# A change to a kernel

A Trainium2 kernel in raw Bass. Each change is traced through the code before it is run; then its result is given, and at the end why.

## The inputs

The reference program's inputs, by name, type and shape:

~~~text
x: float32 [3125, 256]
src: int32 [50000]
dst: int32 [50000]
L0_gnn_W: float32 [256, 256]
L0_gnn_att_src: float32 [4, 64]
L0_gnn_att_dst: float32 [4, 64]
L0_gnn_bias: float32 [256]
L0_mix_Wqkv: float32 [768, 256]
L0_mix_bqkv: float32 [768]
L0_mix_Wproj: float32 [256, 256]
L0_mix_bproj: float32 [256]
L0_mix_temperature: float32 [1, 8, 1, 1]
L0_ffn_Wg: float32 [8, 256]
L0_ffn_bg: float32 [8]
L0_ffn_W1: float32 [8, 1024, 256]
L0_ffn_b1: float32 [8, 1024]
L0_ffn_W2: float32 [8, 256, 1024]
L0_ffn_b2: float32 [8, 256]
~~~

## The kernel

This version passes the check below. Parts that the changes do not touch are left out, as marked.

~~~python
from contextlib import ExitStack, contextmanager
import concourse.bass as bass
from concourse import mybir
F32 = mybir.dt.float32
# ... lines 5 to 10 stand in the diff
ds = bass.ds
P = 128
N = 3125
D = 256
E = 50000
GH, GD = 4, 64
MH, MD = 8, 32
NE, HID = 8, 1024
NT = -(-N // P)
TAIL = N - (NT - 1) * P
NP = NT * P
KD = D // P
HC = HID // P
AH = 2 * GH
HROW = D + GH
# ... lines 26 to 29 left out
BW = NP // NB
EP = 392
EPAD = EP * P
GE = 256
# ... lines 34 to 41 left out
PAD_DST = 4096
BIG = 1e30
TOPK = 2
JB = 4
XR = D + 2
NJ = (TOPK * N + NE * (P - 1)) // P
# ... lines 48 to 54 left out
        self.eng, self.sem, self.n, self.i, self.per, self.k = eng, sem, 0, None, 0, 0
# ... lines 56 to 73 left out
def skewed(loop, n, w, parts):
    far = max(lag for _, lag in parts)
    def turn(i, q):
        for part, lag in parts:
            d = (q - lag) // w
            if isinstance(i, int):
                t = i * w + q - lag
                if 0 <= t < n:
                    part(t, t % w, t // w)
            else:
                part(i * w + (q - lag), (q - lag) % w, i + d if d else i)
    first, end = -(-(far + w) // w), n // w
    for i in range(first):
        for q in range(w):
            turn(i, q)
    with loop(first, end) as i:
        for q in range(w):
            turn(i, q)
    for i in range(end, -(-(n + far) // w)):
        for q in range(w):
            turn(i, q)
def gps_layer(nc, x, src, dst, wcat, wgt, att_src, att_dst, gbias, bqkv, wpt, bproj, temp,
# ... lines 96 to 99 left out
    def sem(name):
        return ctx.enter_context(nc.semaphore(name))
    def dram(name, shape, dt=F32):
        return nc.dram_tensor(name, shape, dt, kind="Internal").ap()
    def ap(t, off, pairs):
        return bass.AP(t.tensor, t.offset + off, pairs)
    def rows(t, n, w, off=0):
        return ap(t, off, [[0, n], [1, w]])
    with ctx:
        XW = 6
        XC = -(-NT // XW)
        LW = 5
# ... lines 112 to 118 stand in the diff
        dl_d = dram("dl_d", [NSP, GE], BF16)
        xs_d = dram("xs_d", [NJ * P, XR])
        sum_d = dram("sum_d", [NP + P, D])
        AW = 32000
        GW = 4000
# ... lines 124 to 126 left out
        identf = sb("identf", [P, P])
# ... lines 128 to 131 left out
        iota_f = sb("iota_f", [P, P])
        iota_p = sb("iota_p", [P, 1])
        nas = sb("nas", [P, NT, AH])
        d3 = sb("d3", [P, NT * GH * 3], BF16)
        small = sb("small", [P, 740])
        A = arena[:, :]
        G = arena[:, AW:AW + GW]
        C = acc[:, :]
        S = small[:, :]
        def view(base, off, words, pat=None, **kw):
            v = base[:, off:off + words]
            return v.rearrange(pat, **kw) if pat else v
# ... lines 144 to 146 left out
        STK = 2 * NT * D + KD * NP
        stack = view(A, STK, MH * NP // 2).bitcast(BF16).rearrange("p (h n) -> p h n", h=MH)
        XB = 4
        xn = [view(A, STK + u * D, D) for u in range(XB)]
        xT = view(A, 2 * NT * D, KD * NP, "p (k n) -> p k n", k=KD)
# ... lines 152 to 158 left out
        SPW = 800
        SPC = NP // SPW
# ... lines 161 to 183 left out
        pair16 = sb("pair16", [3 * MD, MD], BF16)
# ... lines 185 to 196 stand in the diff
        att_s = view(G, 512, KD * AH, "p (k n) -> p k n", k=KD)
        stats = view(G, 600, NT * 6, "p (t s) -> p t s", s=6)
        mv = view(G, 760, NT * 2, "p (t s) -> p t s", s=2)
        rstd = view(G, 820, NT)
        ssq = [view(G, 860 + u * 16, 16) for u in range(2)]
# ... lines 202 to 208 stand in the diff
        mx5 = view(C, 4 * EP, EP * (GH + 1), "p (e h) -> p e h", h=GH + 1)
        fwd = view(C, 9 * EP, EP * GH, "p (e h) -> p e h", h=GH)
# ... lines 211 to 213 left out
        sl_src = view(C, 4 * EP, 2 * GE, "p (u w) -> p u w", u=2).bitcast(I32)
        sl_dst = view(C, 4 * EP + 2 * GE, 2 * GE, "p (u w) -> p u w", u=2).bitcast(I32)
# ... lines 216 to 220 left out
        dsc_i = view(tables, 0, EP).bitcast(I32)
# ... lines 222 to 252 left out
        QO = STK + XB * D
        pd0 = view(A, QO, NQC * P)
        pd1 = view(A, QO + 512, NQC * P)
# ... lines 256 to 262 stand in the diff
        pn = [sb(f"pn{c}", [P, MD]) for c in range(NQC)]
        pn16 = sb("pn16", [P, MD])
        ps = ctx.enter_context(nc.psum_tensor("ps", [P, 8, 512], F32))
# ... lines 266 to 268 left out
        RQ = NB * KD
# ... lines 270 to 282 stand in the diff
        s_xt = sem("xn_transposed")
        s_nsp = sem("node_scores_product")
        s_nas = sem("node_scores")
# ... lines 286 to 297 stand in the diff
        s_kx = sem("k_extended")
# ... lines 299 to 309 stand in the diff
        s_z = sem("pair_sums")
# ... lines 311 to 321 left out
        s_mo = sem("mix_projected")
# ... lines 323 to 331 stand in the diff
        s_mxd = sem("maxima_stored")
        s_edst = sem("padded_edges_stored")
        s_off = sem("tile_offsets_counted")
        s_offp = sem("tile_offsets_summed")
        s_slot = sem("slot_tables_ready")
        s_slg = sem("slot_rows_gathered")
# ... lines 338 to 352 left out
        s_agg = sem("messages_summed")
# ... lines 354 to 364 stand in the diff
        s_shf = sem("shifts_ready")
# ... lines 366 to 368 left out
        s_gs = sem("gate_scores")
# ... lines 370 to 379 stand in the diff
        s_fx = [sem(f"expert_tokens{u}") for u in range(JB)]
# ... lines 381 to 387 left out
        s_tok = sem("token_rows_ready")
# ... lines 389 to 396 stand in the diff
        s_pairT = sem("pair_matrices_transposed")
# ... lines 398 to 410 left out
        gs_i = word(2).bitcast(I32)
        chv = word(12, pat="p (q h) -> p q h", h=GH)
        cin = word(12, pat="p (q h) -> p q h", h=GH)
        iota_e, cnt_e, ntl, endj, basej = (word(NE) for _ in range(5))
        nti = word(NE).bitcast(I32)
        ej, ejc = word(1), word(1)
# ... lines 417 to 429 left out
        NH = NT * GH
        has, mlog, slog, mtop, den, f1, f2 = (tail(NH, "p (t h) -> p t h", h=GH) for _ in range(7))
        dlog = tail(2 * NH, "p (w t h) -> p w t h", w=2, h=GH)
        dexp = tail(2 * NH, "p (w t h) -> p w t h", w=2, h=GH)
        hall = view(H, 0, NT * D, "p (t c) -> p t c", t=NT)
        stats2 = view(G, 800, NT * 6, "p (t s) -> p t s", s=6)
        NX = NT * NE
# ... lines 437 to 439 left out
        top = tail(NX, "p (t e) -> p t e", e=NE)
# ... lines 441 to 451 left out
        dif2 = sb("dif2", [P, NT, GH])[:, :, :]
        egap = sb("egap", [P, NT])
        eexp = sb("eexp", [P, NT])
# ... lines 455 to 478 left out
        def late(t, lag):
            return not isinstance(t, int) or t >= lag
# ... lines 481 to 490 left out
        def _(sp):
# ... lines 492 to 497 left out
            def load_edges(t, v, done):
                for a, b in ((0, full - full % 16), (full - full % 16, full)):
                    sp.dma_start(v[a:b, :], t[a * EP:b * EP].rearrange("(p e) -> p e", e=EP)).then_inc(done, 16)
                sp.dma_start(v[full:full + 1, 0:E - full * EP],
# ... lines 502 to 524 stand in the diff
# ... lines 525 to 537 left out
            def load_weights(b, u, i):
                if u == 0 and not isinstance(b, int):
                    o = i * PIECE - PIECE
                    sp.dma_start(A[:, ds(o, PIECE)], w12[:, ds(o, PIECE)]).then_inc(s_w1, 16)
            skewed(sp.Fori, NBT, NBUF, [(load_batch, 0), (load_weights, 0)])
            sp.dma_start(A[:, PIECES * PIECE:BO], w12[:, PIECES * PIECE:BO]).then_inc(s_w1, 16)
# ... lines 544 to 550 stand in the diff
            sp.wait_ge(s_att2, LC)
            sp.dma_start(sum_d[0:NP, :].rearrange("(t p) c -> p t c", p=P), res[:, :, :]).then_inc(s_res, 16)
# ... lines 553 to 558 left out
            def load_tokens(j, u, i):
                if late(j, JB):
                    sp.wait_ge(s_fy, 16 * (j - JB + 1))
                sp.dma_start(xf[u], xs_d.rearrange("(t p) c -> t p c", p=P)[ds(j, 1)].rearrange("o p c -> (o p) c"))\
                  .then_inc(s_fx[u], 16)
# ... lines 564 to 571 stand in the diff
# ... lines 572 to 584 left out
            for s in range(3):
# ... lines 586 to 592 left out
# ... lines 593 to 612 stand in the diff
                for u in range(2):
                    pool.indirect_dma_start(sl_max[:, u].rearrange("p w c -> p (w c)"), None, max_d,
                                            bass.IndirectOffsetOnAxis(gs_i[:, u:u + 1], 0)).then_inc(s_slg, 16)
            def gather(b, u, i):
# ... lines 617 to 622 left out
                for k in range(SB * TE):
                    pool.indirect_dma_start(gb[u][:, k, 0:HROW], None, h_d,
                                            bass.IndirectOffsetOnAxis(sidx[u][:, k:k + 1], 0))\
# ... lines 626 to 634 stand in the diff
                pool.tensor_tensor(v, v, res[:, c * LW:(c + 1) * LW, :], ALU.add).then_inc(s_own, 1)
            pool.wait_ge(s_zero, 32)
# ... lines 637 to 656 left out
        def _(act):
            A_ = nc.scalar
            it = [None]
            def turns(n, w, *parts):
                skewed(act.Fori, n, w, parts)
            act.dma_start(wgt_s, wgt).then_inc(s_attd, 16)
            act.wait_ge(s_att, 1)
            for h in range(GH):
                q = GD * (h % 2)
                for w, a in ((0, att_src), (GH, att_dst)):
                    act.dma_start(att_s[q:q + GD, h // 2, w + h:w + h + 1],
# ... lines 668 to 696 stand in the diff
                    act.wait_ge(s_ss, t - 1)
                A_.activation(qksq[u], qk[u], ACT.Square).then_inc(s_sq, 1)
            def norms(t, u, i):
                act.wait_ge(s_ss, t + 1)
# ... lines 701 to 707 stand in the diff
                  .then_inc(s_qtc, 1)
            turns(NT, 2, (q_out, 0))
# ... lines 710 to 717 left out
            def beside(t, u, i):
# ... lines 719 to 723 left out
                A_.copy(kb[u].rearrange("p (h c) -> p h c", c=MD), k)
                A_.copy(vb[u], vv[:, ds(t, 1), :].rearrange("p o c -> p (o c)")).then_inc(s_kb, 1)
# ... lines 726 to 732 stand in the diff
                for part in range(2):
                    m = n - part
                    if 0 <= m < NSP_:
                        g, col = m // SPC, slice(m % SPC * SPW, (m % SPC + 1) * SPW)
                        if part:
                            act.wait_ge(s_rem, m + 1)
                        A_.copy(split[part][:, g, col], rem[m % 2] if part else qT[:, g, col]).then_inc(s_spa, 1)
# ... lines 740 to 746 stand in the diff
# ... lines 747 to 767 left out
            for c in range(LC + 1):
# ... lines 769 to 771 left out
                if c:
                    act.wait_ge(s_shf, c)
                    for t in range((c - 1) * LW, c * LW):
                        A_.activation(xn2[:, t, :], res[:, t, :], ACT.Identity, bias=shift2[:, t:t + 1],
# ... lines 776 to 783 stand in the diff
                if late(j, 2):
                    act.wait_ge(s_f1, 2 * j - 2)
                A_.copy(xfT[u], ps[:, 7 * u, 0:D].rearrange("p (k n) -> p k n", k=KD)).then_inc(s_ftc, 1)
# ... lines 787 to 799 left out
        def _(pe):
            MM, TR = nc.tensor.matmul, nc.tensor.transpose
            def turns(n, w, *parts):
                skewed(pe.Fori, n, w, parts)
# ... lines 804 to 810 left out
            def transpose_x(t, u, i):
                pe.wait_ge(s_xn, t + 1)
                if late(t, XB):
                    pe.wait_ge(s_xtc, t - (XB - 1))
# ... lines 815 to 848 stand in the diff
# ... lines 849 to 861 left out
            for u in range(2):
# ... lines 863 to 869 stand in the diff
# ... lines 870 to 894 left out
            pe.wait_ge(s_kvc, 1)
            for c in range(NQC):
# ... lines 897 to 909 stand in the diff
# ... lines 910 to 1042 left out
            for t in range(NT + 1):
                if t < NT:
# ... lines 1045 to 1055 stand in the diff
            def tokens_T2(j, u, i):
# ... lines 1057 to 1084 left out
        def _(dve):
            V = nc.vector
            st = Steps(dve, v_step)
# ... lines 1088 to 1094 stand in the diff
            V.tensor_scalar(zrow[:, D:D + 1].bitcast(I32), iota_p[:, :], float(NP), None, ALU.add).then_inc(s_zrow, 1)
# ... lines 1096 to 1100 left out
            for c in range(XC):
                a, b = XW * c, min(XW * c + XW, NT)
                dve.wait_ge(s_x[c], 16)
                for t in range(a, b):
                    ins = V.bn_stats(stats[:, t, :], res[:, t, :])
                st(ins)
                for t in range(a, b):
# ... lines 1108 to 1113 stand in the diff
                if late(t, XB):
                    dve.wait_ge(s_xt, t - (XB - 1))
# ... lines 1116 to 1138 left out
            for c in range(NQC):
# ... lines 1140 to 1145 stand in the diff
            st(V.tensor_tensor(res[:, :, :], res[:, :, :], under(bres_s, NT), ALU.add))
            def heads(t, u, i):
                dve.wait_ge(s_prj, t + 1)
# ... lines 1149 to 1165 left out
            def unit(t, u, i):
                V.tensor_tensor(kh[:, ds(t, 1), :].rearrange("p o (h c) -> p (o h) c", c=MD), qk[u][:, MH:2 * MH, :],
                                over(rn[u][:, MH:2 * MH], MD), ALU.mult)
                dve.wait_ge(v_step, marks["factors"])
# ... lines 1170 to 1175 stand in the diff
            dve.wait_ge(s_edst_l, 48)
            st(V.tensor_copy(dsc, dsc_i))
# ... lines 1178 to 1219 left out
            st(V.tensor_tensor(r1, r1, d3v[:, :, :, 1], ALU.subtract))
            st(V.tensor_copy(d3v[:, :, :, 2], r1))
# ... lines 1222 to 1229 stand in the diff
            V.tensor_copy(chv[:, 1, :], ap(dsc, EP - 1, [list(dsc.ap[0]), [0, GH]]))
            V.tensor_copy(chv[:, 2, :], ap(dsc, 0, [list(dsc.ap[0]), [0, GH]]))
# ... lines 1232 to 1254 left out
            for m in range(NSP_ + 1):
# ... lines 1256 to 1261 left out
                if m:
                    l = m - 1
                    g, col = l // SPC, slice(l % SPC * SPW, (l % SPC + 1) * SPW)
# ... lines 1265 to 1267 left out
                if m == SPC:
                    dve.wait_ge(s_cft, 1)
# ... lines 1270 to 1280 stand in the diff
            def edge_stage(r):
                if r == R_ROWS:
                    dve.wait_ge(s_slg, 16 * 4)
                    V.tensor_copy(fsrc, sl_src)
                    for u in range(2):
                        ins = V.tensor_scalar(fdl[:, u, :], sl_dst[:, u, :], tsm[:, u:u + 1], None, ALU.subtract)
                    st(ins)
                    V.tensor_copy(fdlb, fdl).then_inc(s_slf, 1)
                    for u in range(2):
                        n = min(P, NS - u * P)
                        dve.wait_ge(s_slt, u + 1)
                        v = ps[:, 7, :].rearrange("p (w k s) -> p w k s", w=2, k=TE)
# ... lines 1293 to 1302 stand in the diff
# ... lines 1303 to 1314 left out
                if r == R_SCAN + 2:
                    dve.wait_ge(s_tr, 2)
                    V.tensor_copy(cin[:, 0:2, :], ps[:, 7, 3 * P:3 * P + 2 * GH].rearrange("p (q h) -> p q h", q=2))\
# ... lines 1318 to 1324 stand in the diff
                    st(ins)
# ... lines 1326 to 1444 left out
            V.tensor_tensor(dlog[:, 1], f2, mtop, ALU.subtract).then_inc(s_fin, 1)
            dve.wait_ge(s_fine, 1)
            st(V.tensor_tensor(den, eden, dexp[:, 0], ALU.mult))
# ... lines 1448 to 1455 stand in the diff
            dve.wait_ge(s_gw, 32)
            def best(c):
                q = slice(c * LW, (c + 1) * LW)
                dve.wait_ge(s_gs, (c + 1) * LW)
# ... lines 1460 to 1467 left out
            for c in range(LC + 1):
# ... lines 1469 to 1488 left out
# ... lines 1489 to 1495 stand in the diff
            st(ins)
            for k in range(TOPK):
# ... lines 1498 to 1504 stand in the diff
            V.tensor_scalar(xrow[:, :, D].bitcast(I32), tile0[:, 0:NT], iota_p[:, 0:1], None, ALU.add)
            V.tensor_copy(xrow[:, :, D + 1], pr[0][:, :]).then_inc(s_tok, 1)
            dve.wait_ge(s_pre, 1)
            tot = ps[:, 1, 0:NX].rearrange("p (t e) -> p t e", e=NE)
            for e in range(NE):
                ins = V.tensor_tensor_scan(cum[:, :, e], tot[:, :, e], zeros_e[:, 0:NT], 0.0, ALU.add, ALU.add)
# ... lines 1511 to 1521 left out
            V.tensor_scalar(ejc, ej, float(NE - 1), None, ALU.min).then_inc(s_sel, 1)
            for k in range(TOPK):
                st(V.tensor_tensor(mp, msk[k], pos, ALU.mult))
# ... lines 1525 to 1531 stand in the diff
# ... lines 1532 to 1584 left out
~~~

## The check

Each version is built for the chip and then run in the instruction-level simulator with its race detector on. The run must end, and the outputs must be finite and agree with the reference within bounds. A version can fail by a data race, a semaphore race, a deadlock, NaN or inf, wrong values, a read of memory that it has not written, or a refusal by the build. The simulator fills memory that was never written with NaN and refuses most reads of bytes that still belong to an earlier tile.

## Change 1, to the kernel above

~~~diff
--- before.py
+++ after.py
@@ -5,6 +5,7 @@
 I32 = mybir.dt.int32
 U32 = mybir.dt.uint32
 BF16 = mybir.dt.bfloat16
+U8 = mybir.dt.uint8
 ALU = mybir.AluOpType
 ACT = mybir.ActivationFunctionType
 X = mybir.AxisListType.X
@@ -112,7 +113,9 @@
         LC = NT // LW
         assert LC * LW == NT
         h_d = dram("h_d", [NP, HROW])
-        as_d = dram("as_d", [NP, GH])
+        lo_d = dram("lo_d", [EP * P], BF16)
+        hi_d = dram("hi_d", [EP * P], U8)
+        sc_d = dram("sc_d", [P, GH * EP])
         src_d = dram("src_d", [NG, GE], I32)
         dst_d = dram("dst_d", [NG, GE], I32)
         max_d = dram("max_d", [NG, GE * (GH + 1)])
@@ -185,12 +188,14 @@
         w1_s = view(A, 0, NE * KD * HID, "p (e k n) -> p e k n", e=NE, k=KD)
         w2_s = view(A, NE * KD * HID, NE * HC * D, "p (e c n) -> p e c n", e=NE, c=HC)
         wa_off = 0
-        wcat_s = view(C, 0, KD * 1024, "p (k n) -> p k n", k=KD)
-        wacc_s = view(C, 2048, KD * AH, "p (k n) -> p k n", k=KD)
+        HX = D + AH
+        wh_s = view(C, 0, KD * HX, "p (k n) -> p k n", k=KD)
+        wq_s = view(C, KD * HX, KD * 3 * D, "p (k n) -> p k n", k=KD)
         bqk_s = view(C, 2064, 2 * D)
         bv_s = view(C, 2576, D)
         bres_s = view(C, 2832, D)
-        hrow = [view(C, 3600 + u * 264, 264) for u in range(2)]
+        HB = 4
+        hrow = [view(A, 8000 + u * HX, HX) for u in range(HB)]
         qk = [view(C, 4128 + u * 512, 512, "p (h c) -> p h c", c=MD) for u in range(2)]
         qksq = [view(C, 5152 + u * 512, 512, "p (h c) -> p h c", c=MD) for u in range(2)]
         wgt_s = view(G, 0, KD * D, "p (k n) -> p k n", k=KD)
@@ -202,7 +207,7 @@
         rn = [view(G, 900 + u * 16, 16) for u in range(2)]
         tempb = view(G, 940, MH)
         ssmin = view(G, 950, 2 * MH)
-        sco = view(G, 2024, EP * GH, "p (e h) -> p e h", h=GH)
+        sco = view(G, 2024, EP * GH, "p (h e) -> p h e", h=GH)
         src_i = view(G, 2024 + EP * GH, EP).bitcast(I32)
         fadd = view(C, 2 * EP, EP)
         badd = view(C, 3 * EP, EP)
@@ -256,7 +261,27 @@
         pdm = view(A, QO + 1024, NQC * P)
         pde = view(A, QO + 1536, MD)
         pdf = view(A, QO + 1600, 3 * MD)
-        zrow = view(A, QO + 2048, XR)
+        zrow = view(C, 3600, XR)
+        FP = 2 * GH
+        FM = 2 * JB
+        NQ = P // JB
+        NM = EP * FP
+        NHI = 112
+        lob = [view(A, u * NM // 2, NM // 2).bitcast(BF16) for u in range(2)]
+        hib = [view(A, NM + u * NM // 4, NM // 4).bitcast(U8) for u in range(2)]
+        o = NM + NM // 2
+        mskd = [view(A, o + u * EP, EP) for u in range(FM)]
+        o += FM * EP
+        assert o <= 8000
+        tsp = view(A, 9100, 3 * NT * GH // 2).bitcast(BF16).rearrange("p (s n) -> p s n", s=3)
+        rsel = view(A, 9300, 60)
+        hi_of = view(A, 9360, 1)
+        lane = view(A, 9361, 2).bitcast(I32)
+        lane_f = view(A, 9363, 1)
+        part_i = view(A, 9400, EP).bitcast(I32)
+        lo_b = view(A, 9800, EP // 2).bitcast(BF16)
+        hi_b = view(A, 10000, EP // 4).bitcast(U8)
+        fst = [view(A, STK + 3400 + u * EP, EP) for u in range(2)]
         bres2 = view(C, 6200, D)
         rsd = view(G, 970, NT)
         ftc = [view(G, 1000 + g * 512, 512) for g in range(KD)]
@@ -270,13 +295,15 @@
         done_after = [[t for t in range(NT) if g == KD - 1 and b * BW < (t + 1) * P <= (b + 1) * BW]
                       for b in range(NB) for g in range(KD)]
         s_const = sem("constants_ready")
-        s_x = [sem(f"x_loaded{c}") for c in range(XC)]
+        s_x = [sem(f"node_rows_loaded{c}") for c in range(XC)]
         s_w = sem("projection_weights_loaded")
         s_att = sem("att_zeroed")
         s_attd = sem("att_loaded")
         v_step, a_step, g_step, p_step = sem("vector_steps"), sem("scalar_steps"), sem("gpsimd_steps"), sem("tensor_steps")
         s_wa = sem("score_weights_product")
         s_wac = sem("score_weights_ready")
+        s_wh = sem("h_weights_loaded")
+        s_hp = sem("h_products")
         s_var = sem("variances_ready")
         s_sd = sem("deviations_ready")
         s_xn = sem("normalized_tiles")
@@ -286,12 +313,21 @@
         s_xtc = sem("xn_transposed_in_sbuf")
         s_prj = sem("projected_tiles")
         s_prv = sem("qkv_psum_read")
-        s_hst = [sem(f"h_stored{u}") for u in range(2)]
+        s_hst = [sem(f"h_stored{u}") for u in range(HB)]
         s_hrow = sem("h_row_in_sbuf")
         s_sq = sem("queries_and_keys_squared")
         s_ss = sem("squared_norms")
         s_nrm = sem("norms")
-        s_ast = sem("source_scores_stored")
+        s_prep = sem("score_fetch_inputs")
+        s_lod = sem("source_parts_stored")
+        s_lol = [sem(f"source_parts_loaded{u}") for u in range(2)]
+        s_ohl = sem("low_onehots")
+        s_fp = sem("candidate_scores")
+        s_fm = sem("scores_selected")
+        s_fq = sem("scores_gathered")
+        s_fe = sem("score_rows_in_sbuf")
+        s_scd = sem("score_rows_stored")
+        s_scl = sem("edge_scores_loaded")
         s_qn = sem("q_normalized")
         s_qt = sem("q_transposed")
         s_qtc = sem("q_transposed_in_sbuf")
@@ -299,11 +335,8 @@
         s_kb = sem("k_and_v_copied")
         s_phi = sem("pair_features")
         s_kv = sem("pair_features_used")
-        s_kvc = sem("kv_sums_in_sbuf")
-        s_cft = sem("coefficients_transposed")
-        s_cfc = sem("coefficients_in_sbuf")
-        s_cf0 = sem("square_coefficients")
-        s_cfd = sem("coefficients_done")
+        s_kvc = sem("coefficient_parts_ready")
+        s_cft = sem("coefficient_products")
         s_pair = sem("pair_matrices")
         s_spl = [sem(f"split_part{g}") for g in range(KD)]
         s_stk = [sem(f"stack_loaded{g}") for g in range(KD)]
@@ -323,9 +356,7 @@
         s_mor = sem("mix_added")
         s_esrc = sem("sources_loaded")
         s_edst_l = sem("destinations_loaded")
-        s_epad = sem("source_padding_set")
-        s_dpad = sem("destination_padding_set")
-        s_sg = [sem(f"scores_gathered{u}") for u in range(4)]
+        s_epad = sem("edge_padding_set")
         s_sh = sem("neighbour_values_moved")
         s_shr = sem("chunk_values_ready")
         s_tr = sem("small_transposes")
@@ -354,11 +385,9 @@
         s_accd = sem("sums_added")
         s_w1 = sem("expert_weights_loaded")
         s_w2 = sem("late_expert_weights_loaded")
-        s_hl = [sem(f"h_reloaded{c}") for c in range(LC)]
         s_own = sem("own_messages")
-        s_fin2 = sem("final_weights_normalized")
         s_att2 = sem("own_messages_added")
-        s_fin = sem("final_exponents")
+        s_fin = sem("final_factors")
         s_fine = sem("final_weights")
         s_var2 = sem("variances2_ready")
         s_sd2 = sem("deviations2_ready")
@@ -370,10 +399,7 @@
         s_gw = sem("gate_weights_loaded")
         s_sel = sem("experts_chosen")
         s_pre = sem("ranks_summed")
-        s_e2 = sem("second_gate_exp")
-        s_ez = sem("second_gate_gap")
         s_pos = sem("token_positions")
-        s_ejp = sem("expert_row_product")
         s_ej = sem("expert_row_ready")
         s_zero = sem("token_slots_cleared")
         s_sc = sem("tokens_scattered")
@@ -389,8 +415,7 @@
         s_fw = sem("expert_results_weighted")
         s_fy = sem("expert_results_added")
         s_jt = sem("expert_word_written")
-        s_res = sem("residuals_stored")
-        s_out = sem("outputs_stored")
+        s_res = sem("rows_stored")
         s_zrow = sem("zero_row_ready")
         s_zero_v = sem("zeros_ready")
         s_pairb = sem("pair_matrices_ready")
@@ -502,23 +527,50 @@
                              t[full * EP:E].rearrange("(a e) -> a e", a=1)).then_inc(done, 16)
             sp.wait_ge(s_epad, 1)
             load_edges(src, src_i, s_esrc)
-            sp.wait_ge(s_dpad, 1)
+            sp.wait_ge(s_epad, 2)
             load_edges(dst, dsc_i, s_edst_l)
-            sp.dma_start(wcat_s, wcat).then_inc(s_w, 16)
+            sp.dma_start(wh_s[:, :, 0:D], wcat[:, :, 0:D]).then_inc(s_wh, 16)
+            sp.dma_start(wq_s, wcat[:, :, D:]).then_inc(s_w, 16)
             sp.dma_start(bqk_s, rows(bqkv, P, 2 * D)).then_inc(s_w, 16)
             sp.dma_start(bv_s, rows(bqkv, P, D, 2 * D)).then_inc(s_w, 16)
             sp.dma_start(tempb, rows(temp, P, MH)).then_inc(s_w, 16)
-            sp.wait_ge(s_nas, 1)
-            sp.dma_start(as_d.rearrange("(t p) h -> p t h", p=P), nas[:, :, 0:GH]).then_inc(s_ast, 16)
+            def store_scores(q):
+                sp.wait_ge(s_fe, q + 1)
+                for c in range(JB):
+                    sp.dma_start(ap(sc_d, (c * NQ + q * FP) * GH * EP, [[EP, NQ], [1, EP]]),
+                                 fst[q % 2][c * NQ:(c + 1) * NQ, :]).then_inc(s_scd, 16)
+            sp.wait_ge(s_prep, 1)
+            for c in range(JB):
+                for t, v in ((lo_d, lo_b), (hi_d, hi_b)):
+                    sp.dma_start(ap(t, c * EP, [[JB * EP, NQ], [1, EP]]), v[c * NQ:(c + 1) * NQ, :]).then_inc(s_lod, 16)
             sp.wait_ge(s_esrc, 48)
             sp.dma_start(src_d.rearrange("g w -> (g w)").rearrange("(p e) -> p e", e=EP), src_i).then_inc(s_edst, 16)
             sp.wait_ge(s_edst_l, 48)
             sp.dma_start(dst_d.rearrange("g w -> (g w)").rearrange("(p e) -> p e", e=EP), dsc_i).then_inc(s_edst, 16)
-            def store_h(t, u, i):
+            sp.wait_ge(s_lod, 16 * 2 * JB)
+            def load_parts(m):
+                u = m % 2
+                if m >= 2:
+                    sp.wait_ge(s_fq, 2 * (m - 1))
+                sp.dma_start(lob[u], rows(lo_d, P, NM, m * NM)).then_inc(s_lol[u], 16)
+                sp.dma_start(hib[u][0:NHI, :], rows(hi_d, NHI, NM, m * NM)).then_inc(s_lol[u], 16)
+            def store_h(t):
                 sp.wait_ge(s_hrow, t + 1)
-                sp.dma_start(h_d.rearrange("(t p) c -> t p c", p=P)[ds(t, 1)].rearrange("o p c -> (o p) c"),
-                             hrow[u][:, 0:HROW]).then_inc(s_hst[u], 16)
-            skewed(sp.Fori, NT, 2, [(store_h, 0)])
+                sp.dma_start(h_d[t * P:(t + 1) * P, :], hrow[t % HB][:, 0:HROW]).then_inc(s_hst[t % HB], 16)
+            load_parts(0)
+            load_parts(1)
+            for t in range(NT):
+                store_h(t)
+            for m in range(2, NQ // 2):
+                load_parts(m)
+                if m % 4 == 2 and m > 2:
+                    store_scores(m // 4 - 1)
+            store_scores(3)
+            sp.wait_ge(s_scd, 16 * 4 * JB)
+            sp.dma_start(sco.rearrange("p h e -> p (h e)"), sc_d).then_inc(s_scl, 16)
+            sp.dma_start(xs_d.rearrange("(j p) c -> p j c", p=P), ap(zrow, 0, [list(zrow.ap[0]), [0, NJ], [1, XR]]))\
+              .then_inc(s_zero, 16)
+            sp.dma_start(sum_d[NP:NP + P, :], zrow[:, 0:D]).then_inc(s_zero, 16)
             stack_parts(sp, 0)
             sp.dma_start(wpt_s, wpt).then_inc(s_wpt, 16)
             sp.wait_ge(s_slf, 1)
@@ -544,7 +596,7 @@
             sp.wait_ge(s_accd, NS)
             for c in range(LC):
                 sp.dma_start(hall[:, c * LW:(c + 1) * LW, :],
-                             h_d.rearrange("(t p) c -> p t c", p=P)[:, c * LW:(c + 1) * LW, 0:D]).then_inc(s_hl[c], 16)
+                             h_d.rearrange("(t p) c -> p t c", p=P)[:, c * LW:(c + 1) * LW, 0:D]).then_inc(s_x[c], 16)
             sp.dma_start(bgb, rows(bg, P, NE)).then_inc(s_gw, 16)
             sp.dma_start(wg_s, wg).then_inc(s_gw, 16)
             sp.dma_start(b1_s[:, :], b1).then_inc(s_w2, 16)
@@ -564,8 +616,8 @@
             skewed(sp.Fori, NJ, JB, [(load_tokens, 0)])
             sp.wait_ge(s_fy, 16 * NJ)
             sp.dma_start(out.rearrange("n c -> (n c)").rearrange("(p w) -> p w", p=P),
-                         sum_d[0:N, :].rearrange("n c -> (n c)").rearrange("(p w) -> p w", p=P)).then_inc(s_out, 16)
-            sp.wait_ge(s_out, 16)
+                         sum_d[0:N, :].rearrange("n c -> (n c)").rearrange("(p w) -> p w", p=P)).then_inc(s_res, 16)
+            sp.wait_ge(s_res, 32)
         @block.gpsimd
         def _(pool):
             st = Steps(pool, g_step)
@@ -593,20 +645,14 @@
                 pool.iota(pde[q], pattern=[[1, MD]], base=0, channel_multiplier=-1,
                           allow_small_or_imprecise_dtypes=True).then_inc(s_pair, 1)
                 pool.wait_ge(s_pair, s + 1)
-            pool.wait_ge(s_ast, 16)
-            pool.wait_ge(s_esrc, 48)
-            for j in range(EP):
-                if j == EP - 64:
-                    pool.wait_ge(s_slot, 1)
-                    pool.wait_ge(s_edst, 32)
-                    for u in range(2):
-                        idx = bass.IndirectOffsetOnAxis(gs_i[:, u:u + 1], 0)
-                        pool.indirect_dma_start(sl_src[:, u, :], None, src_d, idx).then_inc(s_slg, 16)
-                        pool.indirect_dma_start(sl_dst[:, u, :], None, dst_d, idx).then_inc(s_slg, 16)
-                pool.indirect_dma_start(sco[:, j, :], None, as_d, bass.IndirectOffsetOnAxis(src_i[:, j:j + 1], 0))\
-                    .then_inc(s_sg[j % 4], 16)
+            pool.wait_ge(s_slot, 1)
+            pool.wait_ge(s_edst, 32)
             for u in range(2):
-                pool.wait_ge(s_hst[u], 16 * ((NT + 1 - u) // 2))
+                idx = bass.IndirectOffsetOnAxis(gs_i[:, u:u + 1], 0)
+                pool.indirect_dma_start(sl_src[:, u, :], None, src_d, idx).then_inc(s_slg, 16)
+                pool.indirect_dma_start(sl_dst[:, u, :], None, dst_d, idx).then_inc(s_slg, 16)
+            for u in range(HB):
+                pool.wait_ge(s_hst[u], 16 * ((NT + HB - 1 - u) // HB))
             st(pool.memset(ptick[:, :], 0.0))
             def slot_maxima():
                 pool.wait_ge(s_mxd, 16)
@@ -626,9 +672,9 @@
                         .then_inc(s_gg[u], 16)
             slot_maxima()
             skewed(pool.Fori, NBT, NBUF, [(gather, 0)])
-            pool.wait_ge(s_fin2, 1)
+            pool.wait_ge(s_fin, 2)
             for c in range(LC):
-                pool.wait_ge(s_hl[c], 16)
+                pool.wait_ge(s_x[c], 32)
                 v = hall[:, c * LW:(c + 1) * LW, :].rearrange("p t (h c) -> p t h c", h=GH)
                 st(pool.tensor_tensor(v, v, over(f2[:, c * LW:(c + 1) * LW, :], GD), ALU.mult))
                 v = hall[:, c * LW:(c + 1) * LW, :]
@@ -668,29 +714,31 @@
                                   a[h:h + 1, :].rearrange("a c -> c a")).then_inc(s_attd, 16)
             act.dma_start(bres_s, rows(gbias, P, D)).then_inc(s_w, 16)
             act.dma_start(bres2, rows(bproj, P, D)).then_inc(s_w, 16)
-            act.wait_ge(s_zrow, 2)
-            act.dma_start(xs_d.rearrange("(j p) c -> p j c", p=P), ap(zrow, 0, [list(zrow.ap[0]), [0, NJ], [1, XR]]))\
-               .then_inc(s_zero, 16)
-            act.dma_start(sum_d[NP:NP + P, :], zrow[:, 0:D]).then_inc(s_zero, 16)
             for c in range(XC):
                 act.wait_ge(s_var, c + 1)
                 A_.activation(rsd[:, XW * c:min(XW * c + XW, NT)], rstd[:, XW * c:min(XW * c + XW, NT)], ACT.Sqrt)\
                   .then_inc(s_sd, 1)
             act.wait_ge(s_wa, 1)
-            act.copy(wacc_s, ps[:, 7, 0:KD * AH].rearrange("p (k n) -> p k n", k=KD)).then_inc(s_wac, 1)
+            act.copy(wh_s[:, :, D:HX], ps[:, 7, 0:KD * AH].rearrange("p (k n) -> p k n", k=KD)).then_inc(s_wac, 1)
             def keep_T(t, u, i):
                 act.wait_ge(s_xt, t + 1)
                 A_.copy(xT[:, :, ds(t * P, P)], ps[:, u, 0:D].rearrange("p (k n) -> p k n", k=KD)).then_inc(s_xtc, 1)
-            turns(NT, XB, (keep_T, 0))
-            act.wait_ge(s_nsp, 1)
-            A_.copy(nas[:, :, :], ps[:, 5, 0:NT * AH].rearrange("p (t c) -> p t c", c=AH)).then_inc(s_nas, 1)
-            act.wait_ge(s_nas, 1)
-            def rows_out(t, u, i):
-                act.wait_ge(s_prj, t + 1)
-                if late(t, 2):
-                    act.wait_ge(s_hst[u], 16 * i)
-                A_.copy(hrow[u][:, D:HROW], nas[:, ds(t, 1), 0:GH].rearrange("p o c -> p (o c)"))
-                A_.copy(hrow[u][:, 0:D], ps[:, 3 * u, 0:D]).then_inc(s_hrow, 1)
+            def rows_out(t):
+                act.wait_ge(s_hp, t + 1)
+                if t >= HB:
+                    act.wait_ge(s_hst[t % HB], 16 * (t // HB))
+                A_.copy(hrow[t % HB], ps[:, 4 + t % 2, 0:HX]).then_inc(s_hrow, 1)
+                act.copy(nas[:, t, :], ps[:, 4 + t % 2, D:HX]).then_inc(s_nas, 1)
+            for t in range(NT + 1):
+                if t < NT:
+                    keep_T(t, t % XB, 0)
+                if t:
+                    rows_out(t - 1)
+            for q in range(4):
+                act.wait_ge(s_fq, FP * (q + 1))
+                if q >= 2:
+                    act.wait_ge(s_scd, 16 * JB * (q - 1))
+                act.copy(fst[q % 2], ps[:, 6 + q % 2, 0:EP]).then_inc(s_fe, 1)
             def squares(t, u, i):
                 act.wait_ge(s_prv, t + 1)
                 if late(t, 2):
@@ -701,7 +749,7 @@
                 if late(t, 2):
                     act.wait_ge(s_qn, t - 1)
                 A_.activation(rn[u], ssq[u], ACT.Sqrt).then_inc(s_nrm, 1)
-            turns(NT, 2, (rows_out, 0), (squares, 0), (norms, 1))
+            turns(NT, 2, (squares, 0), (norms, 1))
             def q_out(t, u, i):
                 act.wait_ge(s_qt, t + 1)
                 A_.copy(qT[:, :, ds(t * P, P)], ps[:, 6 + u, 0:D].rearrange("p (g n) -> p g n", g=KD))\
@@ -726,7 +774,7 @@
             act.wait_ge(s_qn, NT)
             act.wait_ge(s_prv, NT)
             act.wait_ge(s_qt, NT)
-            act.wait_ge(s_zero, 32)
+            act.wait_ge(s_scl, 16)
             turns(NT, 2, (extend, 0), (beside, 1))
             act.wait_ge(s_kv, NT)
             for n in range(NSP_ + 1):
@@ -740,7 +788,7 @@
             stack_parts(act, 1)
             for g in range(KD):
                 act.wait_ge(s_stk[g], 16 * 3 * QC)
-            act.wait_ge(s_cfd, 1)
+            act.wait_ge(s_kvc, 3)
             for n in range(RQ * NQC):
                 for half in range(2):
                     act.wait_ge(s_z, 2 * n + half + 1)
@@ -776,8 +824,8 @@
                                       scale=wait_w[:, t:t + 1]).then_inc(s_xn2, 1)
                     for t in range((c - 1) * LW, c * LW):
                         tokens_T(t, t % 2, t // 2)
-            act.wait_ge(s_ez, 1)
-            A_.activation(eexp[:, :], egap[:, :], ACT.Exp).then_inc(s_e2, 1)
+            act.wait_ge(s_sel, 1)
+            A_.activation(eexp[:, :], egap[:, :], ACT.Exp).then_inc(s_fine, 1)
             act.wait_ge(s_w2, 16 * (EL + 2))
             def tokens_T2(j, u, i):
                 act.wait_ge(s_ft, j + 1)
@@ -815,34 +863,60 @@
                 for k in range(KD):
                     last = TR(ps[:, u, k * P:(k + 1) * P], xn[u][:, k * P:(k + 1) * P], identf[:, :])
                 last.then_inc(s_xt, 1)
-            def node_scores(t):
+            def h_rows(t):
                 pe.wait_ge(s_xtc, t + 1)
+                if t >= 2:
+                    pe.wait_ge(s_nas, t - 1)
                 for k in range(KD):
-                    last = MM(ps[:, 5, t * AH:(t + 1) * AH], xT[:, k, t * P:(t + 1) * P], wacc_s[:, k, :],
+                    last = MM(ps[:, 4 + t % 2, 0:HX], xT[:, k, t * P:(t + 1) * P], wh_s[:, k, :],
                               start=(k == 0), stop=(k == KD - 1))
-                return last
+                last.then_inc(s_hp, 1)
             for t in range(NT + 2):
                 if t < NT:
                     transpose_x(t, t % XB, t // XB)
                 if t == 2:
                     pe.wait_ge(s_wac, 1)
+                    pe.wait_ge(s_wh, 16)
                 if t >= 2:
-                    last = node_scores(t - 2)
-            last.then_inc(s_nsp, 1)
+                    h_rows(t - 2)
             pe.wait_ge(s_pairb, 1)
             for c in range(NQC):
                 last = TR(psb[:, c * MD:(c + 1) * MD], pairb[0:MD, c, :], identb[0:MD, 0:MD])
             last.then_inc(s_pairT, 1)
+            pe.wait_ge(s_prep, 2)
+            pe.wait_ge(s_nas, NT)
+            def candidates(i):
+                if i % 2 == 0:
+                    pe.wait_ge(s_ohl, i // 2 + 1)
+                for c in range(JB):
+                    n = i * JB + c
+                    if n >= 6:
+                        pe.wait_ge(s_fm, n - 5)
+                    col = slice((n % FP) * EP, (n % FP + 1) * EP)
+                    for s in range(3):
+                        last = MM(ps[0:NT * GH, n % 6, 0:EP], tsp[:, s, :], lob[i // 2 % 2][:, col], start=(s == 0), stop=(s == 2))
+                    last.then_inc(s_fp, 1)
+            def collect(i):
+                q, k = i // FP, i % FP
+                pe.wait_ge(s_fm, (i + 1) * JB)
+                if k == 0 and q >= 2:
+                    pe.wait_ge(s_fe, q - 1)
+                for c in range(JB):
+                    last = MM(ps[c * NQ:(c + 1) * NQ, 6 + q % 2, 0:EP], rsel[0:NT * GH, 28 - 4 * k:60 - 4 * k],
+                              mskd[(i * JB + c) % FM][0:NT * GH, :], start=(k == 0), stop=(k == FP - 1), skip_group_check=True)
+                last.then_inc(s_fq, 1)
+            for i in range(NQ + 1):
+                if i < NQ:
+                    candidates(i)
+                if i:
+                    collect(i - 1)
             pe.wait_ge(s_w, 16 * 6)
-            pe.wait_ge(s_nas, 1)
             def project(t, u, i):
                 if late(t, 2):
-                    pe.wait_ge(s_hrow, t - 1)
                     pe.wait_ge(s_prv, t - 1)
-                for o_, s in ((ps[:, 3 * u, 0:D], slice(0, D)), (ps[:, 3 * u + 1, :], slice(D, 3 * D)),
-                              (ps[:, 3 * u + 2, 0:D], slice(3 * D, 4 * D))):
+                for o_, s in ((ps[:, 3 * u + 1, :], slice(0, 2 * D)), (ps[:, 3 * u + 2, 0:D], slice(2 * D, 3 * D))):
                     for k in range(KD):
-                        last = MM(o_, xT[:, k, t * P:(t + 1) * P], wcat_s[:, k, s], start=(k == 0), stop=(k == KD - 1))
+                        last = MM(o_, xT[:, k, t * P:(t + 1) * P], wq_s[:, k, s], start=(k == 0), stop=(k == KD - 1))
                 last.then_inc(s_prj, 1)
             for t in range(NT):
                 project(t, t % 2, t // 2)
@@ -863,7 +937,6 @@
                 last = MM(ps[0:1, 5, u * P:(u + 1) * P], tsc[:, u:u + 1], identf[:, :], start=True, stop=True)
             last.then_inc(s_offp, 1)
             pe.wait_ge(s_prv, NT)
-            pe.wait_ge(s_hrow, NT)
             pe.wait_ge(s_zero_v, 1)
             for g in range(4):
                 MM(ps[:, g, :], zz[:, 0:P], zz, start=True, stop=False, skip_group_check=True)
@@ -897,13 +970,13 @@
                 for g in range(KD):
                     last = TR(ps[:, 4 + g, c * P:(c + 1) * P], ftc[g][:, c * P:(c + 1) * P], identf[:, :])
             last.then_inc(s_cft, 1)
-            pe.wait_ge(s_cfc, 1)
+            pe.wait_ge(s_kvc, 2)
             for g in range(KD):
                 for c in range(NQC):
                     MM(ps[0:MD, 6, g * P:(g + 1) * P], pn[c][:, :], coef[c][g], start=(c == 0), stop=False)
                 last = MM(ps[0:MD, 6, g * P:(g + 1) * P], pn16[:, :], cf16[g], start=False, stop=True)
-            last.then_inc(s_cf0, 1)
-            pe.wait_ge(s_cfd, 1)
+            last.then_inc(s_cft, 1)
+            pe.wait_ge(s_kvc, 3)
             pe.wait_ge(s_stk[0], 16 * 3 * QC)
             pe.wait_ge(s_wpt, 16)
             def edge_stage(r):
@@ -1045,11 +1118,11 @@
                     tokens_T(t, t % 2, t // 2)
                 if t:
                     gate(t - 1, (t - 1) % 2, 0)
-            pe.wait_ge(s_sel, 1)
+            pe.wait_ge(s_sel, 2)
             MM(ps[:, 0, 0:NX], lower[:, :], msum.rearrange("p t e -> p (t e)"), start=True, stop=True)
             MM(ps[:, 1, 0:NX], onesf[:, :], msum.rearrange("p t e -> p (t e)"), start=True, stop=True).then_inc(s_pre, 1)
-            pe.wait_ge(s_sel, 2)
-            MM(ps[0:1, 2, 0:P], ejc, identf[:, :], start=True, stop=True).then_inc(s_ejp, 1)
+            pe.wait_ge(s_sel, 3)
+            MM(ps[0:1, 2, 0:P], ejc, identf[:, :], start=True, stop=True).then_inc(s_pre, 1)
             pe.wait_ge(s_ej, 1)
             pe.wait_ge(s_w1, 16 * (PIECES + 1))
             pe.wait_ge(s_w2, 16 * (EL + 2))
@@ -1088,7 +1161,7 @@
             def turns(n, w, per, *parts):
                 skewed(lambda first, end: st.loop(first, end, per), n, w, parts)
             V.memset(src_i, 0).then_inc(s_epad, 1)
-            V.memset(dsc_i, PAD_DST).then_inc(s_dpad, 1)
+            V.memset(dsc_i, PAD_DST).then_inc(s_epad, 1)
             dve.wait_ge(s_const, 5)
             V.memset(zrow, 0.0).then_inc(s_zrow, 1)
             dve.wait_ge(s_zrow, 1)
@@ -1108,6 +1181,11 @@
                     ins = V.bn_aggr(mv[:, t, :], stats[:, t, :])
                 st(ins)
                 V.tensor_scalar(rstd[:, a:b], mv[:, a:b, 1], EPS_LN, None, ALU.add).then_inc(s_var, 1)
+            dve.wait_ge(s_esrc, 48)
+            st(V.tensor_scalar(part_i, src_i, P - 1, None, ALU.bitwise_and))
+            st(V.tensor_copy(lo_b, part_i))
+            st(V.tensor_scalar(part_i, src_i, P.bit_length() - 1, None, ALU.logical_shift_right))
+            V.tensor_copy(hi_b, part_i).then_inc(s_prep, 1)
             dve.wait_ge(s_sd, XC)
             st(V.reciprocal(rstd, rsd))
             def normalize(t, u, i):
@@ -1140,6 +1218,36 @@
                 ins = V.tensor_scalar(pn[c][:, :], psb[:, c * MD:(c + 1) * MD], -1.0, None, ALU.mult)
             st(ins)
             st(V.tensor_copy(pn[0][0:MD, :], identf[0:MD, 0:MD]))
+            V.memset(rsel, 0.0)
+            st(V.tensor_copy(lane[:, 0:1], iota_p[:, :]))
+            st(V.tensor_scalar(lane[:, 1:2], lane[:, 0:1], GH - 1, None, ALU.bitwise_and))
+            st(V.tensor_copy(lane_f, lane[:, 1:2]))
+            V.tensor_scalar(rsel[:, 28:28 + GH], iota_f[:, 0:GH], lane_f, None, ALU.is_equal)
+            st(V.tensor_scalar(lane[:, 1:2], lane[:, 0:1], 2, None, ALU.logical_shift_right))
+            st(V.tensor_copy(hi_of, lane[:, 1:2]))
+            dve.wait_ge(s_nas, NT)
+            a_s = nas[:, :, 0:GH]
+            r0 = dif2
+            part = [tsp[:, s, :].rearrange("p (t h) -> p t h", h=GH) for s in range(3)]
+            st(V.tensor_copy(part[0], a_s))
+            st(V.tensor_tensor(r0, a_s, part[0], ALU.subtract))
+            st(V.tensor_copy(part[1], r0))
+            st(V.tensor_tensor(r0, r0, part[1], ALU.subtract))
+            V.tensor_copy(part[2], r0).then_inc(s_prep, 1)
+            def low_onehots(m):
+                dve.wait_ge(s_lol[m % 2], 32 * (m // 2) + 32)
+                V.tensor_scalar(lob[m % 2], lob[m % 2], iota_p[:, 0:1], None, ALU.is_equal).then_inc(s_ohl, 1)
+            low_onehots(0)
+            for n in range(P):
+                m = n // FP
+                if n % FP == 1 and m + 1 < P // FP:
+                    low_onehots(m + 1)
+                dve.wait_ge(s_fp, n + 1)
+                if n >= FM:
+                    dve.wait_ge(s_fq, n // JB - 1)
+                e = n % FP
+                V.scalar_tensor_tensor(mskd[n % FM][0:NT * GH, :], hib[m % 2][0:NT * GH, e * EP:(e + 1) * EP], hi_of[0:NT * GH, 0:1],
+                                       ps[0:NT * GH, n % 6, 0:EP], ALU.is_equal, ALU.mult).then_inc(s_fm, 1)
             dve.wait_ge(s_w, 16 * 6)
             dve.wait_ge(s_xn, NT)
             st(V.tensor_tensor(bres_s, bres_s, bres2, ALU.add))
@@ -1170,6 +1278,8 @@
                 V.tensor_tensor(qn[:, ds(t, 1), :].rearrange("p o (h c) -> p (o h) c", c=MD), qk[u][:, 0:MH, :],
                                 over(rn[u][:, 0:MH], MD), ALU.mult).then_inc(s_qn, 1)
             a, z = slice(0, NT), slice(1, NT + 1)
+            for u in range(HB):
+                dve.wait_ge(s_hst[u], 16 * ((NT + HB - 1 - u) // HB))
             def count(t, u, i):
                 st(V.tensor_scalar(below, dsc, tile0[:, ds(t, 1)], None, ALU.is_lt, ALU.add, accum_out=cnt[:, ds(t, 1)]))
             V.memset(cnt, 0.0)
@@ -1222,8 +1332,6 @@
             dve.wait_ge(s_prj, NT)
             dve.wait_ge(s_nrm, NT)
             dve.wait_ge(s_qn, NT)
-            dve.wait_ge(s_hst[0], 16 * ((NT + 1) // 2))
-            dve.wait_ge(s_hst[1], 16 * (NT // 2))
             V.memset(zz, 0.0).then_inc(s_zero_v, 1)
             V.memset(fadd[:, 0:1], 0.0)
             V.memset(badd[:, EP - 1:EP], 0.0)
@@ -1270,11 +1378,11 @@
                     for g_ in range(KD):
                         for c in range(NQC):
                             ins = V.tensor_copy(coef[c][g_], ps[:, 4 + g_, c * P:(c + 1) * P])
-                    ins.then_inc(s_cfc, 1)
-            dve.wait_ge(s_cf0, 1)
+                    ins.then_inc(s_kvc, 1)
+            dve.wait_ge(s_cft, 2)
             for g in range(KD):
                 ins = V.tensor_copy(coef[0][g][0:MD, :], ps[0:MD, 6, g * P:(g + 1) * P])
-            ins.then_inc(s_cfd, 1)
+            ins.then_inc(s_kvc, 1)
             rv = rowv[0:GH]
             R0, R1, R2, R3, R4, R5, R6, R7 = (rv[:, q, :] for q in range(8))
             n1 = P - 1
@@ -1293,10 +1401,10 @@
                         V.tensor_copy(tsrc[:, u * P:u * P + n].rearrange("p s k -> p k s"), v[:, 0, :, 0:n])
                         V.tensor_copy(tdl[:, u * P:u * P + n].rearrange("p s k -> p k s"), v[:, 1, :, 0:n]).then_inc(s_slc, 1)
                 if r == R_SCAN:
-                    for j in range(4):
-                        dve.wait_ge(s_sg[j], 16 * (EP // 4))
+                    dve.wait_ge(s_scl, 16)
+                    dve.wait_ge(s_zero, 32)
                     for h in range(GH):
-                        ins = V.tensor_tensor_scan(fwd[:, :, h], fadd, sco[:, :, h], -BIG, ALU.add, ALU.max)
+                        ins = V.tensor_tensor_scan(fwd[:, :, h], fadd, sco[:, h, :], -BIG, ALU.add, ALU.max)
                     st(ins)
                     V.tensor_copy(chv[:, 0, :], fwd[:, EP - 1, :]).then_inc(s_sh, 1)
                 if r == R_SCAN + 1:
@@ -1318,7 +1426,7 @@
                         .then_inc(s_b7, 1)
                     dve.wait_ge(s_b7, 2)
                     for h in range(GH):
-                        ins = V.tensor_tensor_scan(fwd[:, :, h], fadd, sco[:, :, h], cin[:, 0, h:h + 1], ALU.add, ALU.max)
+                        ins = V.tensor_tensor_scan(fwd[:, :, h], fadd, sco[:, h, :], cin[:, 0, h:h + 1], ALU.add, ALU.max)
                     st(ins)
                     for h in range(GH):
                         ins = V.tensor_tensor_scan(back(mx5[:, :, h]), back(badd), back(fwd[:, :, h]), -BIG, ALU.add, ALU.max)
@@ -1448,8 +1556,8 @@
             st(V.tensor_tensor(den, den, dexp[:, 1], ALU.add))
             st(V.reciprocal(den, den))
             V.tensor_tensor(f1, dexp[:, 0], den, ALU.mult)
-            V.tensor_tensor(f2, dexp[:, 1], den, ALU.mult).then_inc(s_fin2, 1)
-            dve.wait_ge(s_fin2, 1)
+            V.tensor_tensor(f2, dexp[:, 1], den, ALU.mult).then_inc(s_fin, 1)
+            dve.wait_ge(s_fin, 2)
             V.tensor_copy(iota_e, iota_f[:, 0:NE])
             st(V.memset(zeros_e, 0.0))
             V.tensor_scalar(rowval, iota_p[:, :], float(TAIL), None, ALU.is_lt)
@@ -1489,7 +1597,7 @@
                 if c >= 2:
                     best(c - 2)
             best(LC - 1)
-            V.tensor_tensor(egap[:, :], top[:, :, 1], top[:, :, 0], ALU.subtract).then_inc(s_ez, 1)
+            V.tensor_tensor(egap[:, :], top[:, :, 1], top[:, :, 0], ALU.subtract).then_inc(s_sel, 1)
             st(V.tensor_copy(ti, topi[:, :, 0:2]))
             for k in range(TOPK):
                 ins = V.tensor_tensor(msk[k], under(iota_e, NT), over(ti[:, :, k], NE), ALU.is_equal)
@@ -1498,7 +1606,7 @@
                 ins = V.tensor_scalar(msk[k][:, NT - 1, :], msk[k][:, NT - 1, :], rowval[:, 0:1], None, ALU.mult)
             st(ins)
             V.tensor_tensor(msum, msk[0], msk[1], ALU.add).then_inc(s_sel, 1)
-            dve.wait_ge(s_e2, 1)
+            dve.wait_ge(s_fine, 2)
             st(V.tensor_scalar(pr[0][:, :], eexp[:, :], 1.0, None, ALU.add))
             st(V.reciprocal(pr[0][:, :], pr[0][:, :]))
             st(V.tensor_tensor(pr[1][:, :], eexp[:, :], pr[0][:, :], ALU.mult))
@@ -1525,7 +1633,7 @@
                 st(V.tensor_reduce(posf[k][:, :], mp, X, ALU.add))
                 ins = V.tensor_copy(posi[k][:, :], posf[k][:, :])
             ins.then_inc(s_pos, 1)
-            dve.wait_ge(s_ejp, 1)
+            dve.wait_ge(s_pre, 2)
             V.tensor_copy(ej_row[:, :], ps[0:1, 2, 0:P]).then_inc(s_ej, 1)
             dve.wait_ge(s_sc, 16 * NT)
             V.tensor_copy(xrow[:, :, D + 1], pr[1][:, :]).then_inc(s_tok, 1)
~~~

### Trace

1. The diff by hunk.
- New dtype U8. DRAM `as_d` gives way to `lo_d`, `hi_d`, `sc_d`.
- `wh_s` and `wq_s` replace `wcat_s` and `wacc_s` in C. `hrow` moves to A 8000 with HB = 4.
- `sco` becomes `p h e`. `zrow` moves to C 3600. New A views: `lob`, `hib`, `mskd`, `tsp`, `rsel`, `hi_of`, `lane`, `lane_f`, `part_i`, `lo_b`, `hi_b`, `fst`.
- New semaphores `s_wh`, `s_hp`, `s_prep`, `s_lod`, `s_lol`, `s_ohl`, `s_fp`, `s_fm`, `s_fq`, `s_fe`, `s_scd`, `s_scl`. Merges into `s_kvc`, `s_cft`, `s_sel`, `s_fin`, `s_fine`, `s_pre`, `s_x`, `s_res`, `s_epad`.
- SP: part stores and loads, `store_h`, `store_scores`, zeroing DMAs.
- Pool: the EP score gathers go.
- ACT: `rows_out` beside `keep_T`, four `fst` copies.
- PE: `h_rows` (banks 4, 5), `candidates` (banks 0 to 5), `collect` (banks 6, 7), a smaller `project`.
- DVE: splitting of indices, one-hots, `mskd` products, changed waits before scans and the tail.

2. Space. NT = 25, HX = 264. `wh_s` is C 0..528, `wq_s` 528..2064, which meets `bqk_s` at 2064. NM = 392 * 8 = 3136. `lob` is A 0..3136, `hib` 3136..4704, `mskd` 4704..7840, under the assertion of 8000. `hrow` is 8000..9056, `tsp` 9100..9250, `rsel` 9300..9360, `part_i` 9400..9792, `lo_b` 9800..9996, `hi_b` 10000..10098. STK = 12800 + 6400 = 19200, so `fst` is 22600..23384, past `pdf`, which ends at 21920. Nothing here collides.

3. First phase. ACT `rows_out(t-1)` needs `s_hp` = t, which `h_rows(t-1)` gives in PE turn t+1, after `transpose_x(t+1)`. That transpose needs `s_xtc` = t-2, already given by `keep_T`. For bank reuse `h_rows(t)` waits `s_nas` t-1, and the `nas` copy is the later of the two reads of that bank. From t = 4 ACT waits `s_hst[t % 4]`; SP reaches `store_h` once `s_prep` 1 and the edge loads arrive, and DVE gives `s_prep` 1 before `normalize`. No cycle exists.

4. Does `s_hst` keep its increments apart? The second store on slot u is issued only after `s_hrow`, which follows ACT's wait for the first. For t = 4, slot 0, the wait is 16, and store 4 follows it. One semaphore per slot closes this.

5. Candidates and selection. For n = 6 PE waits `s_fm` 1, so bank 0 has been read. For n = 8 DVE waits `s_fq` 1, which frees `mskd[0]`; `collect(0)` precedes `candidates(2)` on PE. At n = 12, `s_fq` 2 comes from `collect(1)`, which needs `s_fm` 8. At n = 127, DVE waits `s_fq` 30, and `mskd[7]` was used by collect 29. `collect(31)` waits `s_fm` 128. No deadlock.

6. Loads of parts. `load_parts(2)` waits `s_fq` 2, after which both users of `lob[0]`, and through `s_fm` the reader of `hib[0]`, are done. DVE asks for part 2 at n = 9; `collect(1)` needs only n = 7. `s_lol[u]` is split by slot, and DVE's wait for part m lies before the issue of part m+2. `hib` fills 112 partitions and 100 are read.

7. Operands. The selection product has one PSUM input, a U8 SBUF input and a pointer scalar: legal by the Trainium skill's PSUM page, which allows VectorE one tensor input from PSUM. The four `collect` outputs start at partitions 0, 32, 64, 96. Each `start` clears one bank times one quadrant only, so the four groups in one bank do not disturb each other. `rsel` windows run from 28:60 to 0:32, inside 60 columns.

8. Moved `zrow`. SP has no `s_zrow` wait, but it passed `s_prep` 1, which DVE gives after both writes of `zrow`. `fwd` at C 3528 covers `zrow`; `dve.wait_ge(s_zero, 32)` before the scan closes the overwrite. SP stores `xs_d` and `sum_d` before that wait passes.

9. Removed score gathers. The pool's slot gathers now start directly after `s_slot` and `s_edst` 32. `sl_src` and `sl_dst` cover C 1568..2592, over `wq_s`, `bqk_s`, `bv_s`. The lines that give `s_slot` are left out, so its place relative to the projection readers cannot be checked here. No fault is drawn from it. The `s_slg` target of 64 is a total of the four gathers.

10. `fst` and `s_scd`. SP issues four DMAs per q, each with `.then_inc(s_scd, 16)`, so 64 per q. They are issued at m = 6 (q 0), m = 10 (q 1), m = 14 (q 2), and after the loop (q 3). ACT before reusing a buffer does `act.wait_ge(s_scd, 16 * JB * (q - 1))`: 64 at q = 2, 128 at q = 3.

11. Can q 1's increments meet the wait for 64? `store_scores(1)` waits only `s_fe` 2. ACT gives that at q = 1, with no `s_scd` wait, before it stands at the q = 2 wait. Between m = 6 and m = 10 SP waits `s_fq` 12, 14, 16, 18, which PE gives from `collect`; for those collects PE waits `s_fm` and, at q >= 2 only, `s_fe` q-1. None of these depends on q 0's stores having completed. The eight DMAs of q 0 and q 1 can therefore be outstanding on one semaphore.

12. Does the shared queue order them? The Trainium skill, on DMA queues and completion order, says completion is not FIFO per issuing engine, and that two DMAs in flight on one semaphore can fill each other's count. A total of 64 may hold part of q 1's increments while a q 0 DMA still reads `fst[0]`. Then `act.copy(fst[q % 2], ...)` at q = 2 overwrites it. The same holds at q = 3, where q 2's increments can stand in for q 1's. A long time separates the issues in practice, but no wait makes that an order. The final `sp.wait_ge(s_scd, 256)` is a full total and is sound.

13. Remaining merges. `s_lod` 128, `s_w` 96 (six DMAs) and `s_zero` 32 are totals. `s_x[c]` takes its second 16 much later, after readers of the first, and the waits are for 32. `s_sel` 1, 2, 3, `s_fin` 1, 2 and `s_pre` 1, 2 each come from one engine in order. `s_res` reaches 32 only with the output store issued last. `s_hst` totals are 7, 6, 6, 6 stores, and `(NT + 3 - u) // 4` gives 7, 6, 6, 6.

14. Weighing. Values, shapes and progress look sound. The one open order is `s_scd`: ACT's waits at 64 and 128 can be met by different DMA increments, and this depends on no schedule to be visible to a detector that follows ordering. The overwrite of `fst` is its consequence, and the wait itself is the first thing met. The forecast is a semaphore race; what remains for a pass is a detector that takes the stores of one queue as completing in order.

Verdict before the run: it fails with a semaphore race (chance of passing: 27 in 100).

### Result

The version passed the check. It also gave the right result on a Trainium2 chip.

## Why change 1 passed

A near version failed with a data race:

~~~text
RaceCondition: Single-core race (core 0)
WRITE(sc_d) without proper synchronization with prior op WRITE(sc_d) that updates score_rows_stored to 144, but this WRITE only waited on score_rows_stored >= 128. Both are SDMA packets (numbered per (queue, engine) ring, over the whole run, in the order their producers registered them): prior is packets on HWDGE queue of SP (qSPDynamicHW) engines 0,1,2,3,4,5,6,7,8,9,10,11,12,13,14,15 (#89 on engine 0); current is packets on HWDGE queue of SP (qSPDynamicHW) engines 0,1,2,3,4,5,6,7,8,9,10,11,12,13,14,15 (#95 on engine 0): same ring (engine 0), but no packet from #89 up to (not including) #95 ca [cut]
[cut]
~~~

From that version to this one:

~~~diff
--- before.py
+++ after.py
@@ -566,5 +566,4 @@
                 if m % 4 == 2 and m > 2:
                     store_scores(m // 4 - 1)
-            store_scores(2)
             store_scores(3)
             sp.wait_ge(s_scd, 16 * 4 * JB)
~~~

The weakest place is `s_scd`: ACT's waits for 64 and 128 would be unsafe if two groups of stores could be in flight together. They cannot. Group 0 is issued at m = 6, group 1 at m = 10. Before that, `sp.wait_ge(s_fq, 2 * (m - 1))` asks for 18. Reaching 18 needs `collect(17)`, then one-hot part 8, and so DVE's `s_lol` waits for parts 7 and 8, which SP issued after group 0.

These stores (32 rows) and loads (128 and 112 partitions) each use all 16 engines. The Trainium skill's DMA page says the increment lands only after every earlier write from that engine. Group 0 has therefore landed before group 1 is issued. Likewise 26 at m = 14 covers group 1, and `s_fe` 4 needs part 15, which was issued after group 2.

The near version called `store_scores(2)` twice. Its first call brings `s_scd` to 144 with its first DMA. The repeat, after only `load_parts(15)`, writes the same rows of `sc_d`. Its wait, `s_fe` 3, is already met without part 15, hence "only waited on score_rows_stored >= 128". Packets #89 to #95 fit four stores and two loads, with no completion awaited. This version has only `store_scores(3)` there, to other rows.

The trace in hindsight. Step 11 went wrong: "None of these depends on q 0's stores having completed." It listed `s_fq` 12, 14, 16, 18 but followed them only to `s_fm` and `s_fe`. It left out `pe.wait_ge(s_ohl, i // 2 + 1)` and DVE's `dve.wait_ge(s_lol[m % 2], 32 * (m // 2) + 32)`, which lead back to SP loads issued after the stores.

Step 12 used "completion is not FIFO" without the rest of the rule: the page's example is a later k = 1 DMA behind a k = 16 one. With k = 16 on both, a later full count does cover the earlier writes on every engine. Its claim that "no wait makes that an order" is false, for q = 3 as well as q = 2.

Step 14 inherits the error. It also calls the fault certain for an ordering detector, although the order existed.

To carry over. When several DMAs share a counting semaphore, follow the issuing engine's waits through the other engines to see whether they prove completion of a later DMA on the same queue; if that DMA uses every engine the earlier ones used, they have landed too.
